# A change to a kernel

A Trainium2 kernel in raw Bass for eight cores. Each change is traced through the code before it is run; then its result is given, and at the end why.

## The inputs

The reference program's inputs, by name, type and shape, before any split over the cores:

~~~text
L0_attn_hidden_states: float32 [4, 4096, 1024]
L0_attn_Wqkv_kernel: float32 [1024, 3072]
L0_attn_Wqkv_bias: float32 [3072]
L0_attn_Wo_kernel: float32 [1024, 1024]
L0_attn_Wo_bias: float32 [1024]
L0_attn_rope_cache: float32 [256, 32, 2]
L0_ffn_W_r: float32 [1024, 1024]
L0_ffn_W_k: float32 [1024, 1024]
L0_ffn_W_v: float32 [1024, 1024]
L0_ffn_mu_r: float32 [1024]
L0_ffn_mu_k: float32 [1024]
~~~

## The kernel

This version passes the check below. Parts that the changes do not touch are left out, as marked.

~~~python
import numpy as np
import ml_dtypes
import concourse.bass as bass
import concourse.mybir as mybir
from concourse.bass_utils import run_bass_kernel_spmd
from contextlib import ExitStack
F32 = mybir.dt.float32
F16 = mybir.dt.float16
BF16 = mybir.dt.bfloat16
AF = mybir.ActivationFunctionType
ALU = mybir.AluOpType
AX = mybir.AxisListType
AP = bass.AP
NH, HD, DM = 16, 64, 1024
NT = 18
FIRST, LAST = 2, 17
GROUPS = {1: [[0, 1], [2, 3, 4, 5], [6, 7, 8, 9], [10, 11, 12, 13], [14, 15, 16, 17]],
          3: [[2, 3], [4, 5], [6, 7], [8, 9, 10, 11], [12, 13, 14, 15], [16, 17]]}
BLOCKS = {1: ["k0", "r0", "k1", "v0", "r1", "v1", "k2", "r2", "v2", "k3", "r3", "v3", "k4", "r4", "v4"],
          3: ["k0", "r0", "v0", "k1", "r1", "v1", "k2", "r2", "v2", "k3", "r3", "v3", "k4", "r4", "v4", "k5", "r5", "v5"]}
PAIRS = {st: [(g, tl[2 * i:2 * i + 2], 256 * i) for g, tl in enumerate(GROUPS[st]) for i in range(len(tl) // 2)]
         for st in GROUPS}
PAIRS_TO = {st: [sum(1 for p in PAIRS[st] if p[0] <= g) for g in range(len(GROUPS[st]))] for st in GROUPS}
def in_steps(st, g):
    return st == 3 and g == 0
# ... lines 26 to 28 left out
        n, kn = 0, {"k": 0, "r": 0, "v": 0}
# ... lines 30 to 41 left out
UN, UK = units_of_ffn()
ORDER_KIND = {st: [None] * sum(1 for key in UN if key[0] == st) for st in GROUPS}
for _key, _n in UN.items():
    ORDER_KIND[_key[0]][_n] = _key
LN_LIST = [(1, t) for t in range(NT)] + [(2, t) for t in range(8)] + [(2, "H")] + [(2, t) for t in range(8, NT)]
LN_LIST += [(3, t) for t in range(FIRST, LAST + 1)]
LN = {key: n for n, key in enumerate(LN_LIST)}
BY_ACT = [(3, t) for t in range(4, 8)]
PE_TRANSPOSED = 6
def tp_of(key):
    n = LN[key]
    if n < PE_TRANSPOSED:
        return "tev", n + 1
    if key == (2, "H"):
        return "hw", 16
    before = sum(1 for m in range(PE_TRANSPOSED, n + 1) if m % 2 == n % 2 and LN_LIST[m] != (2, "H"))
    return f"tp{n % 2}", 16 * before
def slot(ph, t):
    return t % 8 if ph == 1 else (t + 2) % 8
APART = (6, 7, 8, 9)
STAY = 14
def slot_counts(plan):
    count, at = [0] * 8, {}
    for ph, t in plan:
        count[slot(ph, t)] += 16
        at[ph, t] = count[slot(ph, t)]
    return at
BY_POOL = [(2, t) for t in range(NT)] + [(3, t) for t in range(FIRST, APART[0])]
LD = slot_counts([(1, t) for t in range(NT)] + [(3, t) for t in range(APART[-1] + 1, STAY)])
LD.update(slot_counts(BY_POOL))
LD.update({(3, t): 16 for t in APART})
STO = slot_counts([(1, t) for t in range(NT)] + [(3, t) for t in range(FIRST, LAST + 1) if t not in APART])
STO.update(slot_counts([(2, t) for t in range(FIRST, STAY)]))
STO.update({(3, t): 16 for t in APART})
def ld_sem(ph, t):
    if ph == 3 and t in APART:
        return f"ldz{t}"
    return f"{'ldg' if (ph, t) in BY_POOL else 'ld'}{slot(ph, t)}"
def sto_sem(ph, t):
    if ph == 3 and t in APART:
        return f"stz{t}"
    return f"{'stg' if ph == 2 else 'sto'}{slot(ph, t)}"
STEPS = 22
FILL = {}
for _j in range(8):
    FILL[(18, 2 + _j) if _j < 6 else (19, _j - 6)] = ("fk", _j)
for _j in range(4):
    FILL[19, 2 + _j] = ("fr", (_j // 2, _j % 2))
for _j, _at in enumerate([(20, 3), (20, 5), (21, 2), (21, 3)]):
    FILL[_at] = ("fv", (_j // 2, _j % 2))
APPLY_AT = {(18, 5): 4, (19, 3): 5, (20, 1): 6, (20, 7): 7}
def units_at(t, n):
    own = []
    if t < NT:
        own += [("k", 0), ("k", 1)]
        if t >= 1:
            own += [("q", 0), ("q", 1)]
        own += [("v", 0), ("v", 1)]
    ahead = 4 if t == 4 else 0
    if n < 0:
        return own[:ahead]
    u = own[ahead + n:ahead + n + 1]
    if (t, n) in FILL:
        u = u + [FILL[t, n]]
    if n >= 6 and t == 4:
        u = u + [("b", n - 6)]
    if n >= 6 and 1 <= t - 4 <= LAST:
        u = u + [("o", n - 6)]
    return u
U2, EA, EO = {}, {}, {}
# ... lines 112 to 122 left out
STEP_OF = {(key[1][1], key[2]): key for key in U2_LIST if key[1][0] == "f"}
def made(st, kind, g, s):
    if in_steps(st, g):
        return "mu", U2[STEP_OF[kind, s]] + 1
    first = sum(1 for key in UK if key[:3] == (st, kind, 0)) if st == 3 else 0
    return f"m{kind}_{st}", UK[st, kind, g, s] - first + 1
def left(st, kind, g, s):
    if in_steps(st, g):
        return ("eo", EO[STEP_OF[kind, s]]) if kind == "v" else ("ea", EA[STEP_OF[kind, s]])
    return f"e{kind}_{st}", made(st, kind, g, s)[1]
def kv_slot(t):
    return 5 if t == 1 else t % 5
def window(i):
    return [0, 1, 2] if i == 1 else [i - 1, i, i + 1 if i < LAST else 1]
def build_nc():
# ... lines 138 to 143 left out
    wo_d = dt("wo", [DM, DM], F32, kind="ExternalInput").ap()
# ... lines 145 to 158 left out
    sb = lambda n, s, d: st.enter_context(nc.sbuf_tensor(n, s, d))
# ... lines 160 to 163 left out
    def shared(name, others):
        with ExitStack() as s0:
            tiles = [s0.enter_context(nc.sbuf_tensor(*o)) for o in others]
        return [sb(name, [128, 8, DM], F16)] + tiles
    wo_sb, th1 = shared("wo_sb", [("th1", [128, 4, DM], F32)])
    with ExitStack() as s0:
        s0.enter_context(nc.sbuf_tensor("th3_low", [128, 2, DM], F32))
        lnf30 = s0.enter_context(nc.sbuf_tensor("lnf30", [128, 8, 272], F16))
    wq_sb, th3 = shared("wq_sb", [("th3", [128, 4, DM], F32)])
    wka_sb, xk30, xr30 = shared("wka_sb", [("xk30", [128, 8, 512], F16), ("xr30", [128, 8, 512], F16)])
    wva_sb, xk31, xr31 = shared("wva_sb", [("xk31", [128, 8, 512], F16), ("xr31", [128, 8, 512], F16)])
    FFN_W = dict(k=wk_sb, r=wr_sb, v=wv_sb)
    ATT_W = dict(q=wq_sb, k=wka_sb, v=wva_sb, o=wo_sb)
# ... lines 177 to 181 left out
    negmu = sb("negmu", [128, 16], F32)
# ... lines 183 to 190 left out
    kq = sb("kq", [128, NT + 1, 2], F32)
    cb = sb("cb", [128, NT], F32)
# ... lines 193 to 197 left out
    FFN_TILES = [("lnf", [128, 2, 8, 272], F16), ("d_fm", [128, 8, 256], F16), ("t_sb", [128, 2, 512], F32),
# ... lines 199 to 201 left out
    ATT_TILES = [("ln2fm", [128, 2, 8, 128], F16), ("bqk", [128, 2 * DM], F16), ("k_tm", [128, DM], F16),
# ... lines 203 to 212 left out
    with ExitStack() as s3:
        for n, s, d in FFN3_TILES:
            ffn3[n] = s3.enter_context(nc.sbuf_tensor(n, s, d))
    with ExitStack() as s1:
        for n, s, d in FFN_TILES:
            ffn[n] = s1.enter_context(nc.sbuf_tensor(n, s, d))
    with ExitStack() as s2:
        for n, s, d in ATT_TILES:
            att[n] = s2.enter_context(nc.sbuf_tensor(n, s, d))
    pj = st.enter_context(nc.psum_tensor("pj", [128, 2, 512], F32))
    pv = st.enter_context(nc.psum_tensor("pv", [128, 2, 512], F32))
    sc = st.enter_context(nc.psum_tensor("sc", [128, 2, 1024], F32))
    def bank(st_, n):
        b = (n + (4 if st_ == 3 else 0)) % 8
        if b < 2:
            return pj[:, b, :]
        if b < 4:
            return pv[:, b - 2, :]
        return sc[:, (b - 4) // 2, 512 * (b % 2):512 * (b % 2) + 512]
# ... lines 232 to 234 left out
    names += [f"{n}{t}" for n in ("ldz", "stz") for t in APART]
    for stg in (1, 3):
        names += [f"{n}_{stg}" for n in ("pc", "mxk", "mxr", "mk", "mr", "mv", "ek", "er", "sq", "ev", "rd")]
    names += ["mu", "ea", "eo", "kb", "qb", "rk", "rq", "sqk", "sqq", "one", "kn", "qn", "nw", "nr", "kq", "cb", "zero",
              "tk", "tq", "ta", "score", "exp", "gate", "pvd", "nm"]
    S = {n: st.enter_context(nc.semaphore(n)) for n in names}
    xtile = lambda ph, t: ffn3[f"x3{t}"][:, :] if ph == 3 and t in APART else xs_sb[:, slot(ph, t), :]
    xkb = {1: [ffn["xk0"], ffn["xk1"]], 3: [xk30, xk31]}
    xrb = {1: [ffn["xr0"], ffn["xr1"]], 3: [xr30, xr31]}
    thb = {1: th1, 3: th3}
    d_fm, t_sb = ffn["d_fm"], ffn["t_sb"]
    tsb = {1: t_sb, 3: ffn3["t3"]}
    def kf_of(stg, g):
        if stg == 1:
            return [ffn["kf0"], ffn["kf1"]][g % 2][:, :, :]
        if len(GROUPS[3][g]) == 2:
            return xkb[3][g % 2][:, :, 256:512]
        return (ffn3["kf3a"] if g == 3 else ffn3["kf3b"])[:, :, :]
    def lnf_of(stg, p, off, dims):
        if stg == 3 and p == 0:
            return AP(lnf30, off, [[8 * 272, 128]] + dims)
        return AP(ffn["lnf"] if stg == 1 else ffn3["lnf3"], (p % 2) * 8 * 272 + off, [[2 * 8 * 272, 128]] + dims)
    def d_of(stg, p):
        if stg == 1:
            return d_fm[:, :, :]
        if p == 0:
            return xr30[:, :, 256:512]
        return (ffn3["d3a"] if p % 2 == 1 else ffn3["d3b"])[:, :, :]
    bo_in = att["attn_tm"][0:1, 0, :]
    def gpsimd_program(g):
        own = [0]
        def step(inst):
            own[0] += 1
            return inst.then_inc(S["pl"], 1)
        def weights(dst, src, cols, sem, lo=0, n=DM):
            g.dma_start(dst[:, :, lo:lo + n],
                        AP(src.tensor, cols + lo, [[src.shape[1], 128], [128 * src.shape[1], 8], [1, n]])
                        ).then_inc(S[sem], 16)
        def rstd(n):
            s = n % 4
            g.wait_ge(S["stt"], n + 1)
            step(g.tensor_scalar(mv[:, s, 2:3], mv[:, s, 1:2], 1e-5, None, ALU.add))
            g.wait_ge(S["pl"], own[0])
            if LN_LIST[n] in BY_ACT:
                step(g.tensor_tensor(mv[:, s, 3:4], mv[:, s, 2:3], consts[:, 0:1], ALU.pow))
                g.wait_ge(S["pl"], own[0])
                g.tensor_scalar(mv[:, s, 2:3], mv[:, s, 0:1], mv[:, s, 3:4], -1.0, ALU.mult, ALU.mult
                                ).then_inc(S["rs"], 1)
            else:
                g.tensor_tensor(mv[:, s, 3:4], mv[:, s, 2:3], consts[:, 0:1], ALU.pow).then_inc(S["rs"], 1)
        def chunk(dst, src, cols, c, sem):
            g.dma_start(dst[:, c, :], AP(src.tensor, c * 128 * src.shape[1] + cols, [[src.shape[1], 128], [1, DM]])
                        ).then_inc(S[sem], 16)
        def load(ph, t):
            src = xscr[t * 128:(t + 1) * 128, :]
            if ph == 3:
                g.wait_ge(S[sto_sem(2, t)], STO[2, t])
            g.dma_start(xtile(ph, t), src).then_inc(S[ld_sem(ph, t)], 16)
        g.wait_ge(S["ld0"], 16)
        g.wait_ge(S["ld1"], 16)
# ... lines 295 to 317 left out
                else:
                    chunk(wq_sb, wqkv_d, 0, c - 16, "wq")
            done = upto
        for t in range(4):
            g.wait_ge(S[sto_sem(1, t + 10)], STO[1, t + 10])
            g.wait_ge(S[sto_sem(1, t)], STO[1, t])
            load(2, t)
# ... lines 325 to 333 left out
        def stabiliser(i):
            a, b, c = window(i)
            g.wait_ge(S["kq"], i + 2)
            step(g.tensor_scalar(cbt[:, 0:1], kq[:, a, 0:1], kq[:, b, 0:1], kq[:, c, 0:1], ALU.max, ALU.max))
            g.wait_ge(S["pl"], own[0])
            step(g.tensor_tensor(cbt[:, 1:2], cbt[:, 0:1], kq[:, i + 1, 1:2], ALU.mult))
            g.wait_ge(S["pl"], own[0])
            step(g.tensor_tensor(cbt[:, 0:1], cbt[:, 1:2], consts[:, 1:2], ALU.pow))
            g.wait_ge(S["pl"], own[0])
            g.tensor_scalar(cb[:, i:i + 1], cbt[:, 0:1], -0.125, None, ALU.mult).then_inc(S["cb"], 1)
        for t in range(STEPS):
            if t == 6:
                rstd(LN[2, "H"])
            if t + 2 < NT:
# ... lines 348 to 356 left out
            if FIRST <= t - 5 < STAY:
                j = t - 5
                g.wait_ge(S["eo"], EO[t - 1, "o", 1])
                g.dma_start(xscr[j * 128:(j + 1) * 128, :], xtile(2, j)).then_inc(S[sto_sem(2, j)], 16)
            if 1 <= t <= 4:
                for c in (2 * t - 2, 2 * t - 1):
                    chunk(wo_sb, wo_d, 0, c, "wo")
            if t == 4:
                g.wait_ge(S["ap"], LN[2, 0] + 1)
                load(2, 8)
            if t == 18:
                g.wait_ge(S["rq"], NT - 1)
                g.wait_ge(S["qn"], NT - 1)
                load(3, 6)
                rstd(LN[3, 4])
            if t == 19:
                rstd(LN[3, 5])
                g.wait_ge(S["score"], 8 * 15)
                load(3, 7)
                load(3, 8)
                g.wait_ge(S["pvd"], 8 * 15)
                load(3, 9)
                rstd(LN[3, 6])
            if t == 20:
                rstd(LN[3, 7])
            if t == 6:
                g.wait_ge(S["ap"], LN[2, "H"] + 1)
                load(2, 9)
            if 10 <= t + 3 < NT:
# ... lines 386 to 389 left out
                load(3, t - 13)
            if 1 <= t - 2 <= LAST:
                stabiliser(t - 2)
        for u in range(8, LAST + 1):
            rstd(LN[3, u])
        for sn in ("wk0", "wk1", "wr0", "wr1", "wv"):
            g.wait_ge(S[sn], 16)
        for sn in ("wq", "wka", "wva", "wo"):
            g.wait_ge(S[sn], 128)
    def sync_program(y):
        def load(ph, t):
            src = x0_d if ph == 1 else xscr
            y.dma_start(xtile(ph, t), src[t * 128:(t + 1) * 128, :]).then_inc(S[ld_sem(ph, t)], 16)
        def ffn_transpose(stg, t):
            p = next(i for i, pr in enumerate(PAIRS[stg]) if t in pr[1])
            o = 16 + 128 * PAIRS[stg][p][1].index(t)
            y.wait_ge(S["ap"], LN[stg, t] + 1)
            if p >= 2:
                y.wait_ge(S[f"mxr_{stg}"], p - 1)
                y.wait_ge(S[f"pc_{stg}"], p)
            y.dma_start(lnf_of(stg, p, o, [[272, 8], [1, 128]]), ln_tm[:, LN[stg, t] % 2, :], transpose=True
                        ).then_inc(S[tp_of((stg, t))[0]], 16)
        def ffn_store(stg, t):
            g = next(i for i, tl in enumerate(GROUPS[stg]) if t in tl)
            y.wait_ge(S[f"rd_{stg}"], UK[stg, "v", g, (GROUPS[stg][g].index(t), 1)] + 1)
            dst = xscr[t * 128:(t + 1) * 128, :] if stg == 1 else out_d[(t - FIRST) * 128:(t - FIRST + 1) * 128, :]
            y.dma_start(dst, xtile(stg, t)).then_inc(S[sto_sem(stg, t)], 16)
        def load_after_store(ph, t):
            y.wait_ge(S[sto_sem(ph, t - 8)], STO[ph, t - 8])
            if ph == 3:
                y.wait_ge(S[sto_sem(2, t)], STO[2, t])
            load(ph, t)
# ... lines 422 to 444 left out
        def ln2_transpose(t):
            y.wait_ge(S["ap"], LN[2, t] + 1)
            y.wait_ge(S["mu"], U2[t - 2, "v", 1] + 1)
            y.dma_start(att["ln2fm"][:, t % 2, :, :], ln_tm[:, LN[2, t] % 2, :], transpose=True
                        ).then_inc(S[tp_of((2, t))[0]], 16)
# ... lines 450 to 505 left out
    def transposed(a, t):
        p = t // 2
        a.wait_ge(S["tpe"], t + 1)
        if p == 2:
            a.wait_ge(S["mxr_1"], 1)
            a.wait_ge(S["pc_1"], 2)
        a.activation(lnf_of(1, p, 16 + 128 * (t % 2), [[272, 8], [1, 128]]),
                     sc[:, t % 2, :].rearrange("p (c n) -> p c n", c=8), AF.Copy).then_inc(S["tev"], 1)
    def ffn_act(a, stg):
        for b in BLOCKS[stg]:
# ... lines 516 to 525 left out
            if kind == "k":
                kf = kf_of(stg, g)
                for j in range(8):
                    a.wait_ge(S[f"mk_{stg}"], made(stg, "k", g, j)[1])
                    if j == 0 and g >= 2:
                        sem, val = made(stg, "v", g - 2, (len(GROUPS[stg][g - 2]) - 1, 1))
                        a.wait_ge(S[sem], val)
                    a.activation(kf[:, j, 0:n], bank(stg, UN[stg, "k", g, j])[:, 0:n], AF.Relu
                                 ).then_inc(S[f"ek_{stg}"], 1)
                    if j >= 2 and j % 2 == 0:
                        a.wait_ge(S[f"ek_{stg}"], left(stg, "k", g, j - 1)[1])
                        a.activation(kf[:, j - 2:j, 0:n], kf[:, j - 2:j, 0:n], AF.Square
                                     ).then_inc(S[f"sq_{stg}"], 1)
                a.wait_ge(S[f"ek_{stg}"], left(stg, "k", g, 7)[1])
                a.activation(kf[:, 6:8, 0:n], kf[:, 6:8, 0:n], AF.Square).then_inc(S[f"sq_{stg}"], 1)
            elif kind == "r":
                for i in range(len(GROUPS[stg][g])):
                    for js in range(2):
                        a.wait_ge(S[f"mr_{stg}"], made(stg, "r", g, (i, js))[1])
                        if g >= 1 and i == 0 and js == 0:
                            sem, val = left(stg, "v", g - 1, (len(GROUPS[stg][g - 1]) - 1, 1))
                            a.wait_ge(S[sem], val)
                        a.activation(thb[stg][:, i, 512 * js:512 * (js + 1)], bank(stg, UN[stg, "r", g, (i, js)]),
                                     AF.Tanh, scale=0.5).then_inc(S[f"er_{stg}"], 1)
    def apply_by_act(a, t):
        n = LN[3, t]
        a.wait_ge(S["rs"], n + 1)
        a.wait_ge(S["ap"], n)
        sem, val = tp_of(LN_LIST[n - 2])
        a.wait_ge(S[sem], val)
        a.activation(ln_tm[:, n % 2, :], xtile(3, t), AF.Identity, bias=mv[:, n % 4, 2:3], scale=mv[:, n % 4, 3:4]
                     ).then_inc(S["ap"], 1)
    def scalar_program(a):
        def load(t):
            a.dma_start(xtile(1, t), x0_d[t * 128:(t + 1) * 128, :]).then_inc(S[ld_sem(1, t)], 16)
# ... lines 561 to 571 left out
        for t in range(STEPS):
            i = t - 3
            for n in range(-1, 8):
                if n >= 0 and 1 <= i <= LAST:
                    p = 8 * (i - 1) + n
                    a.wait_ge(S["score"], p + 1)
                    if n == 0:
                        a.wait_ge(S["cb"], i)
                    if p >= 3:
                        a.wait_ge(S["pvd"], p - 2)
                    a.activation(att["probs"][:, p % 3, :].rearrange("p (e k) -> p e k", e=2),
                                 AP(sc, (p % 2) * 1024, [[2048, 128], [512, 2], [1, 384]]), AF.Exp,
                                 bias=cb[:, i:i + 1], scale=0.125).then_inc(S["exp"], 1)
                for name, js in units_at(t, n):
                    if name in ("b", "o", "fv"):
# ... lines 587 to 631 left out
    own = [0]
    def step(inst):
        own[0] += 1
        return inst.then_inc(S["dve"], 1)
    def stats(v, key):
        n = LN[key]
        ph, t = key
        if t == "H":
            v.wait_ge(S["eo"], EO[5, "o", 1])
            x = xtile(2, 1)
        elif ph == 3 and t >= STAY:
            v.wait_ge(S["eo"], EO[t + 4, "o", 1])
            x = xtile(ph, t)
        else:
            v.wait_ge(S[ld_sem(ph, t)], LD[ph, t])
            x = xtile(ph, t)
        for h in range(2):
            step(v.bn_stats(bns[:, n % 2, 6 * h:6 * h + 6], x[:, 512 * h:512 * (h + 1)]))
        v.wait_ge(S["dve"], own[0])
        v.bn_aggr(mv[:, n % 4, 0:2], bns[:, n % 2, :]).then_inc(S["stt"], 1)
    def apply(v, key):
        n = LN[key]
        x = xtile(2, 1) if key[1] == "H" else xtile(*key)
        v.wait_ge(S["rs"], n + 1)
        if n >= 2:
            sem, val = tp_of(LN_LIST[n - 2])
            v.wait_ge(S[sem], val)
        if n >= 1 and LN_LIST[n - 1] in BY_ACT:
            v.wait_ge(S["ap"], n)
        v.tensor_scalar(ln_tm[:, n % 2, :], x, mv[:, n % 4, 0:1], mv[:, n % 4, 3:4], ALU.subtract, ALU.mult
                        ).then_inc(S["ap"], 1)
    def mix_delta(v, stg, p):
        g, tl, o = PAIRS[stg][p]
        col = lnf_of(stg, p, 15, [[272, 8], [1, 1]])
        end = lnf_of(stg, p - 1, 271, [[272, 8], [1, 1]])
        if stg == 3 and p == 1:
            v.wait_ge(S["tk"], 16 * NT)
            v.wait_ge(S["tq"], 16 * (NT - 1))
        for t in tl:
            sem, val = tp_of((stg, t))
            v.wait_ge(S[sem], val)
        if stg == 1 and p == 0:
            v.memset(col, 0.0).then_inc(S["pc_1"], 1)
        elif stg == 3 and p == 0:
            v.wait_ge(S["hc"], 1)
            v.tensor_copy(col, AP(hcol, 0, [[8, 128], [1, 8], [1, 1]])).then_inc(S["pc_3"], 1)
        elif tl[0] == FIRST:
            v.wait_ge(S["cst"], 64)
            v.tensor_scalar(col, end, bsel_sb[:, 0:1], None, ALU.mult).then_inc(S[f"pc_{stg}"], 1)
        else:
            v.tensor_copy(col, end).then_inc(S[f"pc_{stg}"], 1)
        v.wait_ge(S[f"pc_{stg}"], p + 1)
        step(v.tensor_tensor(d_of(stg, p), lnf_of(stg, p, 16, [[272, 8], [1, 256]]),
                             lnf_of(stg, p, 15, [[272, 8], [1, 256]]), ALU.subtract))
    def mix_part(v, stg, p, which, lo, hi):
        g, tl, o = PAIRS[stg][p]
        dst = (xkb if which == "k" else xrb)[stg][g % 2]
        moff = 8 if which == "k" else 0
        if lo == 0:
            v.wait_ge(S["dve"], own[0])
            if g >= 2:
                sem, val = made(stg, which, g - 2, 7 if which == "k" else (len(GROUPS[stg][g - 2]) - 1, 1))
                v.wait_ge(S[sem], val)
            if stg == 3 and which == "k" and g >= 2 and o == 256 and len(GROUPS[stg][g - 2]) == 2:
                sem, val = made(stg, "v", g - 2, (1, 1))
                v.wait_ge(S[sem], val)
        d = d_of(stg, p)
        for c in range(lo, hi):
            inst = v.scalar_tensor_tensor(dst[:, c, o:o + 256], d[:, c, :], negmu[:, moff + c:moff + c + 1],
                                          lnf_of(stg, p, 272 * c + 16, [[1, 256]]), ALU.mult, ALU.add)
        if hi == 8:
            inst.then_inc(S[f"mx{which}_{stg}"], 1)
    def mix(v, stg, p):
        mix_delta(v, stg, p)
        mix_part(v, stg, p, "k", 0, 8)
        mix_part(v, stg, p, "r", 0, 8)
    def norm_pair(v, stg, a, b):
        stats(v, (stg, a))
        stats(v, (stg, b))
        apply(v, (stg, a))
        apply(v, (stg, b))
    def gated(v, stg, g, i, js):
        u = UK[stg, "v", g, (i, js)]
        for sem, val in (left(stg, "r", g, (i, js)), made(stg, "v", g, (i, js))):
            v.wait_ge(S[sem], val)
        if u >= 2:
            v.wait_ge(S[f"rd_{stg}"], u - 1)
        src = pj[:, U2[STEP_OF["v", (i, js)]] % 2, :] if in_steps(stg, g) else bank(stg, UN[stg, "v", g, (i, js)])
        v.scalar_tensor_tensor(tsb[stg][:, u % 2, :], thb[stg][:, i, 512 * js:512 * (js + 1)], 1.0, src,
                               ALU.add, ALU.mult).then_inc(S[left(stg, "v", g, (i, js))[0]], 1)
    def residual(v, stg, g, i, js):
        u = UK[stg, "v", g, (i, js)]
        x = xtile(stg, GROUPS[stg][g][i])[:, 512 * js:512 * (js + 1)]
        sem, val = left(stg, "v", g, (i, js))
        v.wait_ge(S[sem], val)
        v.scalar_tensor_tensor(x, tsb[stg][:, u % 2, :], 0.25, x, ALU.mult, ALU.add).then_inc(S[f"rd_{stg}"], 1)
    def v_block(v, stg, g):
        before = None
        for i in range(len(GROUPS[stg][g])):
            for js in range(2):
                gated(v, stg, g, i, js)
                if before is not None:
                    residual(v, stg, g, *before)
                before = (i, js)
        residual(v, stg, g, *before)
    def ffn_groups(v):
        G = GROUPS[1]
        for g in range(len(G)):
            v_block(v, 1, g)
            if g + 2 < len(G):
                tl = G[g + 2]
                for i in range(0, len(tl), 2):
                    norm_pair(v, 1, tl[i], tl[i + 1])
                for i in range(len(tl) // 2):
                    mix(v, 1, PAIRS_TO[1][g + 1] + i)
            if g == 3:
                norm_pair(v, 2, 0, 1)
    def vector_program(v):
        v.memset(consts[:, 0:1], -0.5)
        v.memset(knq[:, :, :], 0.0)
        v.memset(row0[:, :], 0.0).then_inc(S["one"], 1)
        v.wait_ge(S["one"], 1)
        v.memset(row0[0:1, :], 1.0)
        v.memset(consts[:, 1:2], 0.5).then_inc(S["pre"], 1)
# ... lines 756 to 771 left out
        def gate(i, n):
            p = 8 * (i - 1) + n
            gi = 1 if i == FIRST else (2 if i == LAST else 0)
            edge = AP(att["probs"], (p % 3) * 768, [[3 * 768, 128], [256, 2], [384, 2], [1, 128]])
            msk = AP(gates_sb, gi * 256, [[768, 128], [128, 2], [0, 2], [1, 128]])
            v.wait_ge(S["exp"], p + 1)
            v.tensor_tensor(edge, edge, msk, ALU.mult).then_inc(S["gate"], 1)
        def norm(i, r):
            q = 4 * (i - 1) + r
            src = lambda off, w: AP(pv, (q % 2) * 512 + off, [[1024, 128], [65, 4], [1, w]])
            v.wait_ge(S["pvd"], 8 * (i - 1) + 2 * r + 2)
            step(v.tensor_scalar(zs[:, 0, :], src(64, 1), 1e-30, None, ALU.max))
            v.wait_ge(S["dve"], own[0])
            step(v.reciprocal(zs[:, 1, :], zs[:, 0, :]))
            v.wait_ge(S["dve"], own[0])
            if r == 0 and i >= 3:
                v.wait_ge(S["ta"], 16 * (i - 2))
            v.tensor_tensor(AP(att["attn_tm"], (i % 2) * DM + 256 * r, [[2 * DM, 128], [64, 4], [1, 64]]), src(0, 64),
                            AP(zs, 4, [[8, 128], [1, 4], [0, 64]]), ALU.mult).then_inc(S["nm"], 1)
# ... lines 791 to 793 left out
        def rope_products(t, src):
            par = 2 if t == 1 else t % 2
            step(v.tensor_tensor(heads(att["t1"], 0), heads(src, 0),
                                 AP(rt, par * 64, [[384, 128], [0, 8], [0, 2], [1, 64]]), ALU.mult))
            step(v.tensor_tensor(halves(att["t2"]), swapped(src),
                                 AP(rt, 192 + par * 64, [[384, 128], [0, 16], [32, 2], [1, 32]]), ALU.mult))
        def k_bias(t):
            v.wait_ge(S["ea"], EA[t, "k", 1])
            if t == 0:
                v.wait_ge(S["gb"], 16)
            v.tensor_tensor(att["k_tm"][:, :], att["k_tm"][:, :], att["bqk"][:, DM:2 * DM], ALU.add
                            ).then_inc(S["kb"], 1)
        def k_rope_a(t):
            v.wait_ge(S["kb"], t + 1)
            rope_products(t, att["k_tm"])
        def k_rope_b(t):
            v.wait_ge(S["dve"], own[0])
            if t >= 1:
                v.wait_ge(S["tk"], 16 * t)
            v.tensor_tensor(att["krot"][:, :], att["t1"][:, :], att["t2"][:, :], ALU.add).then_inc(S["rk"], 1)
        def q_bias(t):
            v.wait_ge(S["ea"], EA[t, "q", 1])
            v.tensor_tensor(att["q_tm"][:, :], att["q_tm"][:, :], att["bqk"][:, 0:DM], ALU.add
                            ).then_inc(S["qb"], 1)
        def q_rope_a(t):
            v.wait_ge(S["qb"], t)
            rope_products(t, att["q_tm"])
        def q_rope_b(t):
            v.wait_ge(S["dve"], own[0])
            if t >= 2:
                v.wait_ge(S["tq"], 16 * (t - 1))
            v.tensor_tensor(att["qrot"][:, :], att["t1"][:, :], att["t2"][:, :], ALU.add).then_inc(S["rq"], 1)
        def max_norm(src, dst, sem, ready, val):
            v.wait_ge(S[ready], val)
            step(v.tensor_reduce(nrm[:, :], src[:, :].rearrange("p (h d) -> p h d", h=NH), AX.X, ALU.add))
            v.wait_ge(S["dve"], own[0])
            v.tensor_reduce(dst, nrm[:, :], AX.X, ALU.max).then_inc(S[sem], 1)
        def spread_norms(t):
            v.wait_ge(S["nr"], 16 * (t + 1))
            v.tensor_reduce(kq[:, t, :], nall[:, :, :].rearrange("p k b -> p b k"), AX.X, ALU.max
                            ).then_inc(S["kq"], 1)
        def out_half(t, js):
            h = slice(512 * js, 512 * (js + 1))
            if t == 4:
                v.wait_ge(S["gc"], 32)
                v.wait_ge(S["mu"], U2[t, "b", js] + 1)
                v.tensor_tensor(att["bo16"][0:1, h], pj[0:1, U2[t, "b", js] % 2, :], bo_in[:, h], ALU.add
                                ).then_inc(S["eo"], 1)
            elif 1 <= t - 4 <= LAST:
                x = xtile(2, t - 4)[:, h]
                v.wait_ge(S["mu"], U2[t, "o", js] + 1)
                v.tensor_tensor(x, pj[:, U2[t, "o", js] % 2, :], x, ALU.add).then_inc(S["eo"], 1)
        def attended(i):
            return 1 <= i <= LAST
        for t in range(STEPS):
# ... lines 849 to 857 left out
            if t in (16, 17):
                stats(v, (3, t - 14))
            if t == 18:
                mix_part(v, 3, 0, "k", 0, 4)
            if t == 19:
                stats(v, (3, 5))
            if attended(i):
                gate(i, 1)
            if t + 2 < NT and t != 6:
                apply(v, (2, t + 2))
            if t in (16, 17):
                apply(v, (3, t - 14))
            if t == 18:
                mix_part(v, 3, 0, "k", 4, 8)
            if attended(i):
                gate(i, 2)
            if attended(i - 1):
                norm(i - 1, 3)
            if t < NT:
                k_bias(t)
                k_rope_a(t)
            if t == 18:
                stats(v, (3, 4))
            if attended(i):
                gate(i, 3)
            if t < NT:
                k_rope_b(t)
            if t == 6:
                apply(v, (2, t + 2))
            if t == 18:
                mix_part(v, 3, 0, "r", 0, 4)
            if t == 20:
                stats(v, (3, 7))
            if t == 21:
                residual(v, 3, 0, 0, 1)
                gated(v, 3, 0, 1, 0)
                gated(v, 3, 0, 1, 1)
            if attended(i):
                gate(i, 4)
                norm(i, 0)
            if t < NT:
                max_norm(att["sqn"], knq[:, t, 0:1], "kn", "sqk", t + 1)
            if 1 <= t < NT:
                q_bias(t)
            if t == 18:
                mix_part(v, 3, 0, "r", 4, 8)
            if t == 19:
                stats(v, (3, 6))
            if t == 20:
                gated(v, 3, 0, 0, 0)
            if attended(i):
                gate(i, 5)
            if 4 <= t <= NT + 1:
                spread_norms(t - 1)
            if 1 <= t < NT:
                q_rope_a(t)
# ... lines 914 to 916 left out
            if 1 <= t < NT:
                q_rope_b(t)
            if t == 20:
                gated(v, 3, 0, 0, 1)
                residual(v, 3, 0, 0, 0)
            out_half(t, 0)
            if attended(i):
                gate(i, 7)
            if 1 <= t < NT:
# ... lines 926 to 928 left out
                spread_norms(t - 1)
            if t == 17:
                mix_delta(v, 3, 0)
            if t == 19:
                mix_delta(v, 3, 1)
                mix_part(v, 3, 1, "k", 0, 8)
            if t == 5:
                stats(v, (2, "H"))
            if t == 9:
                v.wait_ge(S["hr"], 16)
                v.tensor_scalar(AP(hcol, 0, [[8, 128], [1, 8], [1, 1]]),
                                AP(hraw, 0, [[8, 128], [1, 8], [1, 1]]),
                                bsel_sb[:, 0:1], None, ALU.mult).then_inc(S["hc"], 1)
        residual(v, 3, 0, 1, 0)
        residual(v, 3, 0, 1, 1)
        mix_part(v, 3, 1, "r", 0, 8)
        mix(v, 3, 2)
        stats(v, (3, 8))
        stats(v, (3, 9))
# ... lines 948 to 968 left out
    def transpose(t, i):
        t.wait_ge(S["ap"], i + 1)
        if i == 0:
            t.wait_ge(S["idn"], 16)
        if i >= 2:
            t.wait_ge(S["tev"], i - 1)
        for c in range(8):
            last = t.matmul(sc[:, i % 2, 128 * c:128 * (c + 1)], ln_tm[:, i % 2, 128 * c:128 * (c + 1)], ident[:, :],
                            start=True, stop=True)
        last.then_inc(S["tpe"], 1)
    def ffn_pe(t, stg, lo=0, hi=None):
        for b in BLOCKS[stg]:
            kind, g = b[0], int(b[1:])
            if in_steps(stg, g):
                continue
            tl = GROUPS[stg][g]
            n = 128 * len(tl)
            subs = range(8) if kind == "k" else [(i, js) for i in range(len(tl)) for js in range(2)]
            if stg == 1 and b == "k0":
                for i in range(4):
                    transpose(t, i)
            if stg == 1 and b == "r0":
                t.wait_ge(S["ek_1"], 8)
                for i in range(4, PE_TRANSPOSED):
                    transpose(t, i)
            for s in subs:
                u = UN[stg, kind, g, s]
                if u < lo or hi is not None and u >= hi:
                    continue
                first = s in (0, (0, 0))
                if kind == "k" and first:
                    t.wait_ge(S[f"mxk_{stg}"], PAIRS_TO[stg][g])
                if kind == "r" and first:
                    t.wait_ge(S[f"mxr_{stg}"], PAIRS_TO[stg][g])
                if kind == "v" and first:
                    t.wait_ge(S[f"sq_{stg}"], 4 * (g + 1))
                if g == 0 and stg == 1 and kind == "k" and s in (0, 4):
                    t.wait_ge(S["wk0" if s == 0 else "wk1"], 16)
                if g == 0 and stg == 1 and kind == "r" and s in ((0, 0), (0, 1)):
                    t.wait_ge(S["wr0" if s == (0, 0) else "wr1"], 16)
                if g == 0 and stg == 1 and kind == "v" and first:
                    t.wait_ge(S["wv"], 16)
                if stg == 1 and 4 <= u < 8:
                    t.wait_ge(S["tev"], 4)
                if stg == 1 and 12 <= u < 16:
                    t.wait_ge(S["tev"], PE_TRANSPOSED)
                if u >= 8:
                    sem, val = left(*ORDER_KIND[stg][u - 8])
                    t.wait_ge(S[sem], val)
                elif stg == 3 and u < 4:
                    t.wait_ge(S["exp"], 8 * LAST)
                elif stg == 3 and u < 6:
                    t.wait_ge(S["eo"], EO[21, "o", u - 4])
                elif stg == 3:
                    t.wait_ge(S["nm"], 4 * LAST)
                ps = bank(stg, u)
                for c in range(8):
                    if kind == "k":
                        last = t.matmul(ps[:, 0:n], wk_sb[:, c, 128 * s:128 * (s + 1)], xkb[stg][g % 2][:, c, 0:n],
                                        start=(c == 0), stop=(c == 7))
                    else:
                        i, js = s
                        src = xrb[stg][g % 2] if kind == "r" else kf_of(stg, g)
                        last = t.matmul(ps, src[:, c, 128 * i:128 * (i + 1)],
                                        FFN_W[kind][:, c, 512 * js:512 * (js + 1)],
                                        start=(c == 0), stop=(c == 7))
                last.then_inc(S[f"m{kind}_{stg}"], 1)
    def tensor_program(t):
        ffn_pe(t, 1)
        def scores(i, n):
            p = 8 * (i - 1) + n
            if n == 0:
                t.wait_ge(S["tk"], 16 * min(i + 2, NT))
                t.wait_ge(S["tq"], 16 * i)
            if p >= 2:
                t.wait_ge(S["exp"], p - 1)
            for ci, w in enumerate(window(i)):
                for e in range(2):
                    h = slice(64 * e, 64 * e + 64)
                    last = t.matmul(sc[:, p % 2, 512 * e + 128 * ci:512 * e + 128 * (ci + 1)],
                                    att["kT"][h, kv_slot(w), n, :], att["qT"][h, i % 4, n, :], start=True, stop=True)
            last.then_inc(S["score"], 1)
        def values(i, n):
            p = 8 * (i - 1) + n
            q = p // 2
            t.wait_ge(S["gate"], p + 1)
            if n == 0:
                t.wait_ge(S["ea"], EA[min(i + 1, LAST), "v", 1])
            if n % 2 == 0 and q >= 2:
                t.wait_ge(S["nm"], q - 1)
            for e in range(2):
                h = 2 * n + e
                for ci, w in enumerate(window(i)):
                    last = t.matmul(pv[:, q % 2, 65 * (h % 4):65 * (h % 4) + 65],
                                    att["probs"][:, p % 3, 384 * e + 128 * ci:384 * e + 128 * (ci + 1)],
                                    att["vaug"][:, kv_slot(w), 65 * h:65 * h + 65],
                                    start=(ci == 0), stop=(ci == 2))
            last.then_inc(S["pvd"], 1)
        def unit(s, name, js):
            key = (s, name, js)
            u = U2[key]
            if s == 0 and js == 0:
                t.wait_ge(S["wka" if name == "k" else "wva"], 128)
            if s == 1 and name == "q" and js == 0:
                t.wait_ge(S["wq"], 128)
            if name == "k" and js == 0:
                sem, val = tp_of((2, s))
                t.wait_ge(S[sem], val)
            if name == "b" and js == 0:
                t.wait_ge(S["wo"], 128)
                t.wait_ge(S["gc"], 32)
            if name == "o" and js == 0:
                t.wait_ge(S["ta"], 16 * (s - 4))
                if s == 5:
                    t.wait_ge(S["eo"], EO[4, "b", 1])
            if u < 2:
                t.wait_ge(S["ev_1"], UK[1, "v", "all"])
            elif U2_LIST[u - 2][1] in ("b", "o", "fv"):
                t.wait_ge(S["eo"], EO[U2_LIST[u - 2]])
            else:
                t.wait_ge(S["ea"], EA[U2_LIST[u - 2]])
            ps = pj[:, u % 2, :]
            if name == "fk" and js == 0:
                t.wait_ge(S["mxk_3"], PAIRS_TO[3][0])
            if name == "fr" and js == (0, 0):
                t.wait_ge(S["mxr_3"], PAIRS_TO[3][0])
            if name == "fv" and js == (0, 0):
                t.wait_ge(S["sq_3"], 4)
            for c in range(8):
                if name == "fk":
                    last = t.matmul(ps[:, 0:256], wk_sb[:, c, 128 * js:128 * (js + 1)], xk30[:, c, 0:256],
                                    start=(c == 0), stop=(c == 7))
                    continue
                if name in ("fr", "fv"):
                    i, h = js
                    src = xr30[:, :, 0:256] if name == "fr" else kf_of(3, 0)
                    last = t.matmul(ps, src[:, c, 128 * i:128 * (i + 1)],
                                    FFN_W[name[1]][:, c, 512 * h:512 * (h + 1)], start=(c == 0), stop=(c == 7))
                    continue
                cols = slice(512 * js, 512 * (js + 1))
                if name == "b":
                    last = t.matmul(ps[0:1, :], att["bvt_sb"][:, c:c + 1], wo_sb[:, c, cols],
                                    start=(c == 0), stop=(c == 7))
                elif name == "o":
                    if c == 0:
                        t.matmul(ps, row0[:, :], att["bo16"][:, cols], start=True, stop=False)
                    last = t.matmul(ps, att["attnfm"][:, c, :], wo_sb[:, c, cols],
                                    start=False, stop=(c == 7))
                else:
                    last = t.matmul(ps, att["ln2fm"][:, s % 2, c, :], ATT_W[name][:, c, cols],
                                    start=(c == 0), stop=(c == 7))
            last.then_inc(S["mu"], 1)
        for s in range(STEPS):
            for n in range(-1, 8):
                if n >= 0 and 1 <= s - 3 <= LAST:
                    scores(s - 3, n)
                if s == STEPS - 1 and n == 5:
                    ffn_pe(t, 3, 0, 4)
                for name, js in units_at(s, n):
                    unit(s, name, js)
                p = 8 * (s - 4) + n - 2
                if n >= 0 and 0 <= p < 8 * LAST:
                    values(p // 8 + 1, p % 8)
        ffn_pe(t, 3, 4)
    with nc.Block() as block:
        @block.tensor
        def _(t):
            tensor_program(t)
        @block.vector
        def _(v):
            vector_program(v)
        @block.scalar
        def _(a):
            scalar_program(a)
        @block.gpsimd
        def _(g):
            gpsimd_program(g)
        @block.sync
        def _(y):
            sync_program(y)
# ... lines 1149 to 1154 left out
    wo = np.ascontiguousarray(inputs["L0_attn_Wo_kernel"], dtype=np.float32)
# ... lines 1156 to 1168 left out
    mu = np.concatenate([mu_r.reshape(8, 128).T, mu_k.reshape(8, 128).T], axis=1).copy()
# ... lines 1170 to 1198 left out
_NC_CACHE = None
def kernel(**inputs):
    global _NC_CACHE
    in_maps = host_prep(inputs)
    if _NC_CACHE is None:
        _NC_CACHE = build_nc()
    res = run_bass_kernel_spmd(_NC_CACHE, in_maps, core_ids=list(range(8)))
    out = np.empty((4, 4096, DM), np.float32)
    for core in range(8):
        b, h = core // 2, core % 2
        out[b, h * 2048:(h + 1) * 2048] = res.results[core]["out"]
    return out
~~~

## The check

Each version is built for the chip and then run in the instruction-level simulator with its race detector on. The run must end, and the outputs must be finite and agree with the reference within bounds. A version can fail by a data race, a semaphore race, a deadlock, NaN or inf, wrong values, a read of memory that it has not written, or a refusal by the build. The simulator fills memory that was never written with NaN and refuses most reads of bytes that still belong to an earlier tile.

## Change 1, to the kernel above

~~~diff
--- before.py
+++ after.py
@@ -84,11 +84,10 @@
 STEPS = 22
 FILL = {}
 for _j in range(8):
-    FILL[(18, 2 + _j) if _j < 6 else (19, _j - 6)] = ("fk", _j)
+    FILL[18 + _j // 4, (4 + _j) % 8] = ("fk", _j)
 for _j in range(4):
-    FILL[19, 2 + _j] = ("fr", (_j // 2, _j % 2))
-for _j, _at in enumerate([(20, 3), (20, 5), (21, 2), (21, 3)]):
-    FILL[_at] = ("fv", (_j // 2, _j % 2))
+    FILL[19, 4 + _j] = ("fr", (_j // 2, _j % 2))
+    FILL[20, 2 + _j] = ("fv", (_j // 2, _j % 2))
 APPLY_AT = {(18, 5): 4, (19, 3): 5, (20, 1): 6, (20, 7): 7}
 def units_at(t, n):
     own = []
@@ -213,6 +212,9 @@
     with ExitStack() as s3:
         for n, s, d in FFN3_TILES:
             ffn3[n] = s3.enter_context(nc.sbuf_tensor(n, s, d))
+    with ExitStack() as s4:
+        s4.enter_context(nc.sbuf_tensor("upto_xk1", [128, 12416], F32))
+        th14 = s4.enter_context(nc.sbuf_tensor("th14", [128, 4, DM], F32))
     with ExitStack() as s1:
         for n, s, d in FFN_TILES:
             ffn[n] = s1.enter_context(nc.sbuf_tensor(n, s, d))
@@ -223,7 +225,7 @@
     pv = st.enter_context(nc.psum_tensor("pv", [128, 2, 512], F32))
     sc = st.enter_context(nc.psum_tensor("sc", [128, 2, 1024], F32))
     def bank(st_, n):
-        b = (n + (4 if st_ == 3 else 0)) % 8
+        b = [4, 5, 6, 7, 2, 3, 0, 1][n % 8] if st_ == 3 else n % 8
         if b < 2:
             return pj[:, b, :]
         if b < 4:
@@ -235,13 +237,13 @@
     names += [f"{n}{t}" for n in ("ldz", "stz") for t in APART]
     for stg in (1, 3):
         names += [f"{n}_{stg}" for n in ("pc", "mxk", "mxr", "mk", "mr", "mv", "ek", "er", "sq", "ev", "rd")]
-    names += ["mu", "ea", "eo", "kb", "qb", "rk", "rq", "sqk", "sqq", "one", "kn", "qn", "nw", "nr", "kq", "cb", "zero",
+    names += ["df", "px", "mu", "ea", "eo", "kb", "qb", "rk", "rq", "sqk", "sqq", "one", "kn", "qn", "nw", "nr", "kq", "cb", "zero",
               "tk", "tq", "ta", "score", "exp", "gate", "pvd", "nm"]
     S = {n: st.enter_context(nc.semaphore(n)) for n in names}
     xtile = lambda ph, t: ffn3[f"x3{t}"][:, :] if ph == 3 and t in APART else xs_sb[:, slot(ph, t), :]
     xkb = {1: [ffn["xk0"], ffn["xk1"]], 3: [xk30, xk31]}
     xrb = {1: [ffn["xr0"], ffn["xr1"]], 3: [xr30, xr31]}
-    thb = {1: th1, 3: th3}
+    th_of = lambda stg, g: th3 if stg == 3 else (th14 if g == 4 else th1)
     d_fm, t_sb = ffn["d_fm"], ffn["t_sb"]
     tsb = {1: t_sb, 3: ffn3["t3"]}
     def kf_of(stg, g):
@@ -318,6 +320,10 @@
                 else:
                     chunk(wq_sb, wqkv_d, 0, c - 16, "wq")
             done = upto
+        sem, val = left(1, "v", 3, (3, 1))
+        g.wait_ge(S[sem], val)
+        for c in range(8):
+            chunk(wo_sb, wo_d, 0, c, "wo")
         for t in range(4):
             g.wait_ge(S[sto_sem(1, t + 10)], STO[1, t + 10])
             g.wait_ge(S[sto_sem(1, t)], STO[1, t])
@@ -341,6 +347,16 @@
             step(g.tensor_tensor(cbt[:, 0:1], cbt[:, 1:2], consts[:, 1:2], ALU.pow))
             g.wait_ge(S["pl"], own[0])
             g.tensor_scalar(cb[:, i:i + 1], cbt[:, 0:1], -0.125, None, ALU.mult).then_inc(S["cb"], 1)
+        def mix_products(p, which, lo, hi):
+            dst = ((xk30, xk31) if which == "k" else (xr30, xr31))[p]
+            moff = 8 if which == "k" else 0
+            if lo == 0:
+                g.wait_ge(S["df"], p + 1)
+            d = d_of(3, p)
+            for c in range(lo, hi):
+                inst = g.tensor_scalar(dst[:, c, 0:256], d[:, c, :], negmu[:, moff + c:moff + c + 1], None, ALU.mult)
+            if hi == 8:
+                inst.then_inc(S["px"], 1)
         for t in range(STEPS):
             if t == 6:
                 rstd(LN[2, "H"])
@@ -358,9 +374,6 @@
                 j = t - 5
                 g.wait_ge(S["eo"], EO[t - 1, "o", 1])
                 g.dma_start(xscr[j * 128:(j + 1) * 128, :], xtile(2, j)).then_inc(S[sto_sem(2, j)], 16)
-            if 1 <= t <= 4:
-                for c in (2 * t - 2, 2 * t - 1):
-                    chunk(wo_sb, wo_d, 0, c, "wo")
             if t == 4:
                 g.wait_ge(S["ap"], LN[2, 0] + 1)
                 load(2, 8)
@@ -369,6 +382,7 @@
                 g.wait_ge(S["qn"], NT - 1)
                 load(3, 6)
                 rstd(LN[3, 4])
+                mix_products(0, "r", 0, 4)
             if t == 19:
                 rstd(LN[3, 5])
                 g.wait_ge(S["score"], 8 * 15)
@@ -377,8 +391,6 @@
                 g.wait_ge(S["pvd"], 8 * 15)
                 load(3, 9)
                 rstd(LN[3, 6])
-            if t == 20:
-                rstd(LN[3, 7])
             if t == 6:
                 g.wait_ge(S["ap"], LN[2, "H"] + 1)
                 load(2, 9)
@@ -390,6 +402,12 @@
                 load(3, t - 13)
             if 1 <= t - 2 <= LAST:
                 stabiliser(t - 2)
+            if t == 18:
+                mix_products(0, "r", 4, 8)
+            if t == 20:
+                mix_products(1, "k", 0, 8)
+                rstd(LN[3, 7])
+                mix_products(1, "r", 0, 8)
         for u in range(8, LAST + 1):
             rstd(LN[3, u])
         for sn in ("wk0", "wk1", "wr0", "wr1", "wv"):
@@ -545,7 +563,7 @@
                         if g >= 1 and i == 0 and js == 0:
                             sem, val = left(stg, "v", g - 1, (len(GROUPS[stg][g - 1]) - 1, 1))
                             a.wait_ge(S[sem], val)
-                        a.activation(thb[stg][:, i, 512 * js:512 * (js + 1)], bank(stg, UN[stg, "r", g, (i, js)]),
+                        a.activation(th_of(stg, g)[:, i, 512 * js:512 * (js + 1)], bank(stg, UN[stg, "r", g, (i, js)]),
                                      AF.Tanh, scale=0.5).then_inc(S[f"er_{stg}"], 1)
     def apply_by_act(a, t):
         n = LN[3, t]
@@ -681,14 +699,21 @@
         else:
             v.tensor_copy(col, end).then_inc(S[f"pc_{stg}"], 1)
         v.wait_ge(S[f"pc_{stg}"], p + 1)
-        step(v.tensor_tensor(d_of(stg, p), lnf_of(stg, p, 16, [[272, 8], [1, 256]]),
-                             lnf_of(stg, p, 15, [[272, 8], [1, 256]]), ALU.subtract))
+        diff = v.tensor_tensor(d_of(stg, p), lnf_of(stg, p, 16, [[272, 8], [1, 256]]),
+                               lnf_of(stg, p, 15, [[272, 8], [1, 256]]), ALU.subtract)
+        if stg == 3 and p < 2:
+            diff.then_inc(S["df"], 1)
+        else:
+            step(diff)
     def mix_part(v, stg, p, which, lo, hi):
         g, tl, o = PAIRS[stg][p]
         dst = (xkb if which == "k" else xrb)[stg][g % 2]
         moff = 8 if which == "k" else 0
         if lo == 0:
-            v.wait_ge(S["dve"], own[0])
+            if stg == 3 and p < 2:
+                v.wait_ge(S["df"], p + 1)
+            else:
+                v.wait_ge(S["dve"], own[0])
             if g >= 2:
                 sem, val = made(stg, which, g - 2, 7 if which == "k" else (len(GROUPS[stg][g - 2]) - 1, 1))
                 v.wait_ge(S[sem], val)
@@ -701,6 +726,11 @@
                                           lnf_of(stg, p, 272 * c + 16, [[1, 256]]), ALU.mult, ALU.add)
         if hi == 8:
             inst.then_inc(S[f"mx{which}_{stg}"], 1)
+    def mix_sum(v, p, which, no):
+        dst = ((xk30, xk31) if which == "k" else (xr30, xr31))[p]
+        v.wait_ge(S["px"], no)
+        v.tensor_tensor(dst[:, :, 0:256], dst[:, :, 0:256], lnf_of(3, p, 16, [[272, 8], [1, 256]]), ALU.add
+                        ).then_inc(S[f"mx{which}_3"], 1)
     def mix(v, stg, p):
         mix_delta(v, stg, p)
         mix_part(v, stg, p, "k", 0, 8)
@@ -717,7 +747,7 @@
         if u >= 2:
             v.wait_ge(S[f"rd_{stg}"], u - 1)
         src = pj[:, U2[STEP_OF["v", (i, js)]] % 2, :] if in_steps(stg, g) else bank(stg, UN[stg, "v", g, (i, js)])
-        v.scalar_tensor_tensor(tsb[stg][:, u % 2, :], thb[stg][:, i, 512 * js:512 * (js + 1)], 1.0, src,
+        v.scalar_tensor_tensor(tsb[stg][:, u % 2, :], th_of(stg, g)[:, i, 512 * js:512 * (js + 1)], 1.0, src,
                                ALU.add, ALU.mult).then_inc(S[left(stg, "v", g, (i, js))[0]], 1)
     def residual(v, stg, g, i, js):
         u = UK[stg, "v", g, (i, js)]
@@ -858,9 +888,11 @@
             if t in (16, 17):
                 stats(v, (3, t - 14))
             if t == 18:
-                mix_part(v, 3, 0, "k", 0, 4)
+                mix_part(v, 3, 0, "k", 0, 2)
             if t == 19:
                 stats(v, (3, 5))
+            if t == 20:
+                mix_delta(v, 3, 1)
             if attended(i):
                 gate(i, 1)
             if t + 2 < NT and t != 6:
@@ -868,7 +900,7 @@
             if t in (16, 17):
                 apply(v, (3, t - 14))
             if t == 18:
-                mix_part(v, 3, 0, "k", 4, 8)
+                mix_part(v, 3, 0, "k", 2, 4)
             if attended(i):
                 gate(i, 2)
             if attended(i - 1):
@@ -877,7 +909,12 @@
                 k_bias(t)
                 k_rope_a(t)
             if t == 18:
+                mix_part(v, 3, 0, "k", 4, 6)
                 stats(v, (3, 4))
+            if t == 20:
+                stats(v, (3, 7))
+            if t == 19:
+                mix_sum(v, 0, "r", 1)
             if attended(i):
                 gate(i, 3)
             if t < NT:
@@ -885,13 +922,11 @@
             if t == 6:
                 apply(v, (2, t + 2))
             if t == 18:
-                mix_part(v, 3, 0, "r", 0, 4)
-            if t == 20:
-                stats(v, (3, 7))
+                mix_part(v, 3, 0, "k", 6, 8)
             if t == 21:
-                residual(v, 3, 0, 0, 1)
-                gated(v, 3, 0, 1, 0)
-                gated(v, 3, 0, 1, 1)
+                mix_sum(v, 1, "k", 2)
+                residual(v, 3, 0, 1, 0)
+                residual(v, 3, 0, 1, 1)
             if attended(i):
                 gate(i, 4)
                 norm(i, 0)
@@ -899,14 +934,14 @@
                 max_norm(att["sqn"], knq[:, t, 0:1], "kn", "sqk", t + 1)
             if 1 <= t < NT:
                 q_bias(t)
-            if t == 18:
-                mix_part(v, 3, 0, "r", 4, 8)
             if t == 19:
                 stats(v, (3, 6))
             if t == 20:
                 gated(v, 3, 0, 0, 0)
             if attended(i):
                 gate(i, 5)
+            if t == 20:
+                gated(v, 3, 0, 0, 1)
             if 4 <= t <= NT + 1:
                 spread_norms(t - 1)
             if 1 <= t < NT:
@@ -917,8 +952,11 @@
             if 1 <= t < NT:
                 q_rope_b(t)
             if t == 20:
-                gated(v, 3, 0, 0, 1)
                 residual(v, 3, 0, 0, 0)
+                gated(v, 3, 0, 1, 0)
+            if t == 20:
+                residual(v, 3, 0, 0, 1)
+                gated(v, 3, 0, 1, 1)
             out_half(t, 0)
             if attended(i):
                 gate(i, 7)
@@ -929,9 +967,6 @@
                 spread_norms(t - 1)
             if t == 17:
                 mix_delta(v, 3, 0)
-            if t == 19:
-                mix_delta(v, 3, 1)
-                mix_part(v, 3, 1, "k", 0, 8)
             if t == 5:
                 stats(v, (2, "H"))
             if t == 9:
@@ -939,9 +974,7 @@
                 v.tensor_scalar(AP(hcol, 0, [[8, 128], [1, 8], [1, 1]]),
                                 AP(hraw, 0, [[8, 128], [1, 8], [1, 1]]),
                                 bsel_sb[:, 0:1], None, ALU.mult).then_inc(S["hc"], 1)
-        residual(v, 3, 0, 1, 0)
-        residual(v, 3, 0, 1, 1)
-        mix_part(v, 3, 1, "r", 0, 8)
+        mix_sum(v, 1, "r", 3)
         mix(v, 3, 2)
         stats(v, (3, 8))
         stats(v, (3, 9))
@@ -1018,9 +1051,9 @@
                 elif stg == 3 and u < 4:
                     t.wait_ge(S["exp"], 8 * LAST)
                 elif stg == 3 and u < 6:
-                    t.wait_ge(S["eo"], EO[21, "o", u - 4])
+                    t.wait_ge(S["nm"], 4 * LAST)
                 elif stg == 3:
-                    t.wait_ge(S["nm"], 4 * LAST)
+                    t.wait_ge(S["eo"], EO[21, "o", u - 6])
                 ps = bank(stg, u)
                 for c in range(8):
                     if kind == "k":
@@ -1123,13 +1156,13 @@
                 if n >= 0 and 1 <= s - 3 <= LAST:
                     scores(s - 3, n)
                 if s == STEPS - 1 and n == 5:
-                    ffn_pe(t, 3, 0, 4)
+                    ffn_pe(t, 3, 0, 6)
                 for name, js in units_at(s, n):
                     unit(s, name, js)
                 p = 8 * (s - 4) + n - 2
                 if n >= 0 and 0 <= p < 8 * LAST:
                     values(p // 8 + 1, p % 8)
-        ffn_pe(t, 3, 4)
+        ffn_pe(t, 3, 6)
     with nc.Block() as block:
         @block.tensor
         def _(t):
~~~

### Trace

1. Hunks in order.
- FILL: fk at (18,4..7),(19,0..3); fr at (19,4..7); fv at (20,2..5).
- th14: a tile at byte 49664 of the aliased region.
- bank: stage 3 order becomes 4,5,6,7,2,3,0,1.
- Semaphores df and px; thb becomes th_of.
- Pool: the eight wo chunks move ahead of load(2,·); mix_products is new; rstd(LN[3,7]) moves.
- ffn_act and gated use th_of.
- mix_delta increments df for stage 3, p<2; mix_part waits on df; mix_sum is new.
- Vector schedule for t=18..21 and the tail is rearranged.
- ffn_pe: waits of u 4..7 swapped; splits at 6 instead of 4.

2. FILL and pj. Does the two-bank rotation still match? U2 counts own 4+17*6=106, b 2, fills 8+4+4=16, o 34: total 158. The last pair, o at t=21, has indices 156 and 157, so pj 0 and pj 1. `units_at` appends the fill before "o", giving at s=19: fr2, o0, fr3, o1. Each waits for U2_LIST[u-2], so o1 waits for o0's `eo`. That is new at s=19, but s=18 had that pattern (fk4, o0, fk5, o1).

3. Can that wait form a cycle at s=19? out_half(19,0) stands before gate(16,7). Probability 6 has p=126 and needs pvd 124, meaning index 123, emitted at n=5 (8*15+5-2=123). PE reaches o1 at n=7, so the exponent can run. Lines 914 to 916 are left out, but t=18 passes through them with the same o0/o1 dependency. No cycle appears.

4. First fk at (18,4) waits `mxk_3` 1. Vector now gives it in mix_part 6:8, after gate(15,3). That exponent has p=115, needs pvd 113, index 112, which PE emits at s=18, n=2. PE is ahead of it, so this ends. fr0 at (19,4) waits `mxr_3` 1 from mix_sum, placed before gate(16,3); the preceding norm(15,3) needs index 119, emitted at s=19, n=1. Closed.

5. fv units. fv2 at (20,4) waits `eo` of gated(0,0), behind gate(17,4): p=132 needs index 129, emitted at n=3, and score(17,4) precedes the unit. fv3 waits gated(0,1), behind gate(17,5): index 130, n=4. The Vector order is fv0, fv1, fv2, fv3, o0, o1, which equals PE order, so EO values match. t3 slots: u=2 needs `rd_3` 1, residual(0,0) issued before it; u=3 needs 2, residual(0,1) before it. The two remaining residuals run at t=21, before group 1. How the hidden Activation lines 587 to 631 issue the squares cannot be seen; PE waits `sq_3` 4 anyway.

6. Pool products. Who orders xr30[0:256] against wka_sb? mix_delta(3,0) ends t=17, after k_bias(17) waited EA[17,"k",1], which follows PE's last wka read; `g.wait_ge(S["df"], p + 1)` carries it to Pool. The d operand is xr30[256:512], disjoint from the destination. For p=1 the destinations alias wva_sb; out_half(19,·) waited `mu` beyond v of 17 before df reaches 2. Operands are SBUF fp16 with a [P,1] fp32 pointer: legal for Pool, no PSUM.

7. px values: r0 gives 1, k1 gives 2, r1 gives 3, all from Pool; mix_sum waits 1, 2, 3 in that order. Does the last chunk's increment cover the earlier ones? The Trainium skill on the GPSIMD engine says each core takes its own 16 partitions of each instruction in turn, and completion needs all eight cores. No chunk reads another's output. The sum is in place on identical patterns, and fp16 rounding of one product is small. d3a is next written by mix_delta(3,3), after `px` 3.

8. lnf reuse: transpose for p=3 waits `mxr_3` 2, now incremented by mix_sum(1,"r"), the last reader of that half; Pool does not read lnf. lnf30 sits at bytes 8192..12544 of wq_sb. Group 0's tanh writes th3 rows 0 and 1, bytes 0..8191, so mix_sum(0,"r") and the p=1 column copy still find intact lnf30.

9. Pool cycle at t=20? mix_products(1,"k") waits df 2 from mix_delta(3,1), at the start of Vector's t=20. It needs transposes of tiles 4 and 5, applied at (18,5) and (19,3), whose rstd calls lie earlier on Pool. stats(3,7) follows on Vector without Pool's t=20 work; load(3,7) is Pool's t=19. Then rstd(LN[3,7]) serves apply at (20,7). This ends.

10. Banks. Units 0..3 take sc, waiting exp 136. Units 4 and 5 take pv, waiting nm 68, incremented by norm(17,3), which needs pvd 136 emitted at s=21, n=1. Units 6 and 7 take pj 0 and 1, waiting EO o0 and o1 of t=21, matching step 2. Inside s=21, n=5 units 0..5 need `mxk_3` 2: mix_sum(1,"k") precedes out_half(21,0), so no cycle. Later units wait for u-8, the same bank.

11. wo into th1. Group 4 now uses th14, so the last th1 reader is gated of group 3's (3,1); Pool waits exactly `left(1, "v", 3, (3, 1))`. Eight chunks give wo 128. load(2,·) follows, and Vector needs it only after v_block 3: no cycle in the printed lines.

12. th14 occupies 49664..66048. Printed FFN tiles take 8704+4096+4096=16896; six 8192-byte buffers (xk, xr, kf) bring 66048, so it covers the last two with no growth. The name has it start at xk1. If they are xk1 and xr1, r4's first tanh waits `left(stg, "v", g - 1, ...)`, after k3 matmuls read xk1 and r3 read xr1. Group 4 uses index 0 buffers. The order stands in lines 199 to 201, left out; so do some attention-tile fills that might land there before v4 is gated. PE's first attention unit waits `ev_1` for all. Nothing printed shows a clash.

13. Forecast: printed waits close the Pool products, banks, and pj rotation. The riskiest access is th14 over group 3's buffers, closed by the tanh wait on group 3's `ev_1`; its layout and early attention writes leave residual doubt. A pass is expected.

Verdict before the run: it passes the check (chance of passing: 73 in 100).

### Result

The version passed the check. It also gave the right result on a Trainium2 chip.

## Why change 1 passed

A near version was refused by the build:

~~~text
ValueError: I-9765: Engine Pool is invalid for TensorScalarPtr instruction. Must be DVE. A scalar_tensor_tensor runs only on the Vector engine (DVE), and the compiler refuses the program. Use nc.vector.scalar_tensor_tensor
  line 1169, in build_nc: @block.gpsimd
  line 1171, in _: gpsimd_program(g)
  line 386, in gpsimd_program: mix_part(0, "r", 0, 4)
  line 357, in mix_part: inst = g.scalar_tensor_tensor(dst[:, c, 0:256], d[:, c, :], negmu[:, moff + c:moff + c + 1],
~~~

From that version to this one (the hunks that bear on the fault; 6 others are left out):

~~~diff
--- before.py
+++ after.py
@@ -348,5 +348,5 @@
             g.wait_ge(S["pl"], own[0])
             g.tensor_scalar(cb[:, i:i + 1], cbt[:, 0:1], -0.125, None, ALU.mult).then_inc(S["cb"], 1)
-        def mix_part(p, which, lo, hi):
+        def mix_products(p, which, lo, hi):
             dst = ((xk30, xk31) if which == "k" else (xr30, xr31))[p]
             moff = 8 if which == "k" else 0
@@ -355,8 +355,7 @@
             d = d_of(3, p)
             for c in range(lo, hi):
-                inst = g.scalar_tensor_tensor(dst[:, c, 0:256], d[:, c, :], negmu[:, moff + c:moff + c + 1],
-                                              lnf_of(3, p, 272 * c + 16, [[1, 256]]), ALU.mult, ALU.add)
+                inst = g.tensor_scalar(dst[:, c, 0:256], d[:, c, :], negmu[:, moff + c:moff + c + 1], None, ALU.mult)
             if hi == 8:
-                inst.then_inc(S[f"mx{which}_3"], 1)
+                inst.then_inc(S["px"], 1)
         for t in range(STEPS):
             if t == 6:
@@ -730,4 +727,9 @@
         if hi == 8:
             inst.then_inc(S[f"mx{which}_{stg}"], 1)
+    def mix_sum(v, p, which, no):
+        dst = ((xk30, xk31) if which == "k" else (xr30, xr31))[p]
+        v.wait_ge(S["px"], no)
+        v.tensor_tensor(dst[:, :, 0:256], dst[:, :, 0:256], lnf_of(3, p, 16, [[272, 8], [1, 256]]), ALU.add
+                        ).then_inc(S[f"mx{which}_3"], 1)
     def mix(v, stg, p):
         mix_delta(v, stg, p)
@@ -912,4 +914,6 @@
             if t == 20:
                 stats(v, (3, 7))
+            if t == 19:
+                mix_sum(v, 0, "r", 1)
             if attended(i):
                 gate(i, 3)
@@ -921,4 +925,5 @@
                 mix_part(v, 3, 0, "k", 6, 8)
             if t == 21:
+                mix_sum(v, 1, "k", 2)
                 residual(v, 3, 0, 1, 0)
                 residual(v, 3, 0, 1, 1)
@@ -969,4 +975,5 @@
                                 AP(hraw, 0, [[8, 128], [1, 8], [1, 1]]),
                                 bsel_sb[:, 0:1], None, ALU.mult).then_inc(S["hc"], 1)
+        mix_sum(v, 1, "r", 3)
         mix(v, 3, 2)
         stats(v, (3, 8))
~~~

The easiest break was the move of mixing work to Pool. The near version issued `g.scalar_tensor_tensor` there, and the build refused it: "Engine Pool is invalid for TensorScalarPtr instruction. Must be DVE". That Vector-only rule comes from the message.

This version splits the operation. Pool runs only `g.tensor_scalar(dst[:, c, 0:256], d[:, c, :], negmu[:, moff + c:moff + c + 1], None, ALU.mult)`, a form `stabiliser` already uses on Pool with `[P, 1]` pointers. Vector adds the `lnf_of` term in `mix_sum`.

The split makes a handoff, and the code orders it. Pool starts after `g.wait_ge(S["df"], p + 1)`. The last of eight chunks increments `px`, and the Trainium skill's GPSIMD page has an instruction complete only when all eight cores are done, each core taking its share of instructions in turn. `v.wait_ge(S["px"], no)` then meets 1, 2 and 3 in Pool's order r0, k1, r1. For the three mixes that Pool begins, only the sum increments `mxk_3` or `mxr_3` (`mix_part` on Vector still does so for the mixes it makes alone), so TensorE never reads a bare product. The run shows the refusal; dropping one of these waits was not run.

The trace in hindsight. The forecast was right. Steps 6 and 7 decided it: operands, the `df` wait and the `px` order. Step 6 judged Pool legality by operands and memory and never asked which instruction kinds Pool accepts, the point on which the near version failed.

Step 8 is false in "the last reader of that half": `mix_delta(3,2)` later reads it through `end`, column 271, and `pc_3` at 3 protects that read.

Step 5 left the Activation squares to left-out lines. Step 12 guessed that th14 covers xk1 and xr1. The pass settles, for this build, the doubts about th14 and early attention writes, and that the squares reach `sq_3` 4.

To carry over. When arithmetic moves from Vector to Pool, check that the instruction kind itself is allowed on Pool, not only its operands. When it is then split over both engines, check that only the final step raises the semaphore the consumer waits on.
